# A change to a kernel

A Trainium2 kernel in raw Bass. Each change is traced through the code before it is run; then its result is given, and at the end why.

## The inputs

From the reference program:

~~~python
kernel_name = 'mk_recurrent_d1_jaxref_r8_937da6'
~~~

The reference program's inputs, by name, type and shape:

~~~text
L0_attn_x: float32 [8, 1024, 128]
L0_attn_x_proj_w: float32 [64, 128]
L0_attn_dt_proj_w: float32 [128, 32]
L0_attn_dt_proj_b: float32 [128]
L0_attn_A_log: float32 [128, 16]
L0_attn_D: float32 [128]
L0_attn_x_proj_b_w: float32 [64, 128]
L0_attn_dt_proj_b_w: float32 [128, 32]
L0_attn_dt_proj_b_b: float32 [128]
L0_attn_A_b_log: float32 [128, 16]
L0_attn_D_b: float32 [128]
L0_ffn_k0: bool [256, 512]
L0_ffn_k1: bool [512, 512]
L0_ffn_k2: bool [512, 128]
L0_ffn_s0: float32 []
L0_ffn_s1: float32 []
L0_ffn_s2: float32 []
~~~

## The kernel

This version passes the check below.

~~~python
from contextlib import ExitStack
import concourse.bass as bass
from concourse import mybir
F32 = mybir.dt.float32
F32R = mybir.dt.float32r
U8 = mybir.dt.uint8
ALU = mybir.AluOpType
ACT = mybir.ActivationFunctionType
P = 128
BANK = 512
EPS = 1e-5
EXP_AND_LN = "natural_log_exp_and_others"
LOG_SLACK = 7e-8
def after(eng, sem, count):
    if isinstance(count, int) and count <= 0:
        return
    eng.wait_ge(sem, count)
def build_scan_and_gate(nc, x, x_proj, dt_proj, dt_bias, A_log, D_skip, k0, k1, k2, scales, out):
    NB, L, D = x.shape
    S = A_log[0].shape[1]
    R = dt_proj[0].shape[1]
    F = k0.shape[1]
    CH = P // S
    GROUPS = D // CH
    UNITS = 2 * GROUPS
    HALVES = L // BANK
    TILES = L // P
    TH = TILES // HALVES
    FM = F // P
    QUADS = 4
    Q = P // QUADS
    PER_Q = GROUPS // QUADS
    NH = 4
    NCG = 8
    LEAD = 9
    assert D == P and F == BANK and HALVES == 2 and GROUPS == 16 and UNITS % NCG == 0
    def group(k):
        return PER_Q * (k % QUADS) + k // QUADS
    U = UNITS
    body = [
        (0, (9, 9, 9, 10), "net1", 2, 0), (0, (10, 10, 12, 12), "net1", 3, 0),
        (0, (12,), "net0", 0, 1), (0, (13,), "net0", 1, 1), (0, (13,), "net0", 2, 1), (0, (13,), "net0", 3, 1),
        (0, (14, 14, 16, 16), "net2", 0, 0), (1, (16,), "turn", 0, 0), (1, (16,), "turn", 0, 1),
        (0, (17, 17, 17, 18), "net1", 0, 1), (1, (18,), "delta", 0, 0), (1, (18,), "delta", 0, 1),
        (0, (20, 20, 20, 21), "net1", 1, 1), (0, (21, 21, 22, 22), "net1", 2, 1),
        (0, (24, 24, 24, 25), "net1", 3, 1), (1, (25,), "B", 0, 0), (1, (25,), "B", 0, 1),
        (1, (26,), "C", 0, 0), (1, (26,), "C", 0, 1), (0, (28, 28, 28, 29), "net2", 0, 1),
        (1, (29,), "net0", 0, 0), (1, (29,), "net0", 1, 0), (1, (30,), "net0", 2, 0), (1, (30,), "net0", 3, 0),
        (1, (U, U, U, U + 1), "net1", 0, 0), (1, (U + 1,), "delta", 1, 0), (1, (U + 1,), "delta", 1, 1),
        (1, (U + 2, U + 2, U + 4, U + 4), "net1", 1, 0), (1, (U + 4,), "B", 1, 0), (1, (U + 5,), "B", 1, 1),
        (0, (U + 6,), "store", 0, 0), (0, (U + 6,), "store", 0, 1),
        (1, (U + 8,), "C", 1, 0), (1, (U + 8,), "C", 1, 1)]
    start = [step for step in body if step[0] == 1]
    end = [step for step in body if step[0] == 0]
    SETUP = 3
    with ExitStack() as ctx:
        def sb(name, shape, dt=F32):
            return ctx.enter_context(nc.sbuf_tensor(name, shape, dt))
        def sem(name):
            return ctx.enter_context(nc.semaphore(name))
        ident = sb("ident", [P, P])
        spread = sb("spread", [P, GROUPS // 2, P], F32R)
        gather = sb("gather", [P, PER_Q, Q])
        skip_diag = sb("skip_diag", [P, P])
        w0 = sb("w0", [P, F])
        w1 = sb("w1", [P, FM, F])
        w2 = sb("w2", [P, FM, D])
        k0_sb = sb("k0_sb", [P, 2, F], U8)
        k1_sb = sb("k1_sb", [P, FM, F], U8)
        k2_sb = sb("k2_sb", [P, FM, D], U8)
        xp_sb = sb("xp_sb", [R + 2 * S, 2, D])
        dt_sb = sb("dt_sb", [D, 2, R])
        dtT = sb("dtT", [R, 2, D])
        w_delta = sb("w_delta", [D, 2, D])
        w_B = sb("w_B", [D, 2, P])
        w_C = sb("w_C", [D, 2, P])
        neg_A = sb("neg_A", [P, 2, GROUPS])
        a_nat = sb("a_nat", [GROUPS, 2, P])
        a_in = sb("a_in", [P, 2, GROUPS])
        bias_dt = sb("bias_dt", [D, 2])
        skips = sb("skips", [D, 3])
        s_in = sb("s_in", [P, 3])
        s_net = sb("s_net", [P, 3])
        eps = sb("eps", [P, 1])
        x_in = sb("x_in", [P, TILES, D])
        x_res = sb("x_res", [P, TILES, D])
        xnT = sb("xnT", [D, L])
        stats = sb("stats", [P, TILES, 6])
        moments = sb("moments", [P, TILES, 2])
        rough = sb("rough", [P, TILES])
        newton = sb("newton", [P, TILES])
        rstd = sb("rstd", [P, TILES])
        shift = sb("shift", [P, TILES])
        h1 = sb("h1", [P, FM, BANK])
        h2 = sb("h2", [P, FM, BANK])
        gate = sb("gate", [D, L])
        gated = sb("gated", [D, L])
        x_out = sb("x_out", [P, TILES, D])
        ez = sb("ez", [D, L])
        small = sb("small", [D, L])
        delta = sb("delta", [D, L])
        pos = sb("pos", [D, L])
        hi = [sb("delta_hi", [D, L], F32R), sb("u_hi", [D, L], F32R)]
        lo = [sb("delta_lo", [D, L], F32R), sb("u_lo", [D, L], F32R)]
        stack = [[sb(f"{n}_stack{d}", [P, 2, L], F32R) for n in ("delta", "u")] for d in range(2)]
        B_rep = [sb(f"B_rep{d}", [P, L]) for d in range(2)]
        C_rep = [sb(f"C_rep{d}", [P, L]) for d in range(2)]
        a = sb("a", [P, 2, L])
        h = sb("h", [P, NH, L])
        ch = sb("ch", [P, NCG, L])
        d_rep = ctx.enter_context(nc.psum_tensor("d_rep", [P, L], F32))
        u_rep = ctx.enter_context(nc.psum_tensor("u_rep", [P, L], F32))
        y = ctx.enter_context(nc.psum_tensor("y", [P, L], F32))
        work = [ctx.enter_context(nc.psum_tensor(f"work{n}", [P, BANK], F32)) for n in range(2)]
        small_loaded = sem("small_loaded")
        nets_loaded = sem("nets_loaded")
        x_loaded = sem("x_loaded")
        moved = sem("moved")
        ident_zero = sem("ident_zero")
        ident_ready = sem("ident_ready")
        spread_zero = sem("spread_zero")
        spread_built = sem("spread_built")
        gather_ones = sem("gather_ones")
        gather_cut = sem("gather_cut")
        gather_ready = sem("gather_ready")
        const_ready = sem("const_ready")
        dve_step = sem("dve_step")
        act_step = sem("act_step")
        work_full = [sem(f"work_full{n}") for n in range(2)]
        setup_taken = [sem(f"setup_taken{n}") for n in range(2)]
        moments_ready = sem("moments_ready")
        stats_ready = sem("stats_ready")
        log_var_ready = sem("log_var_ready")
        rough_ready = sem("rough_ready")
        newton_step = sem("newton_step")
        xn_ready = sem("xn_ready")
        xnT_ready = sem("xnT_ready")
        z_taken = sem("z_taken")
        e_ready = sem("e_ready")
        ln_ready = sem("ln_ready")
        slope_ready = sem("slope_ready")
        small_ready = sem("small_ready")
        log1p_ready = sem("log1p_ready")
        delta_ready = sem("delta_ready")
        u_ready = sem("u_ready")
        hi_ready = [sem("delta_hi_ready"), sem("u_hi_ready")]
        lo_ready = [sem("delta_lo_ready"), sem("u_lo_ready")]
        stacked = [sem("delta_stacked"), sem("u_stacked")]
        B_ready = sem("B_ready")
        C_ready = sem("C_ready")
        h1_ready = sem("h1_ready")
        h2_ready = sem("h2_ready")
        net_out = sem("net_out")
        gate_ready = sem("gate_ready")
        d_rep_ready = sem("d_rep_ready")
        a_ready = sem("a_ready")
        u_rep_ready = sem("u_rep_ready")
        bx_ready = sem("bx_ready")
        h_ready = sem("h_ready")
        ch_ready = sem("ch_ready")
        summed = sem("summed")
        gated_ready = sem("gated_ready")
        out_ready = sem("out_ready")
        def cols(half):
            return slice(half * BANK, (half + 1) * BANK)
        def taken(i, ahead, units, step, arg, half):
            b = i + ahead
            if step in ("net0", "net1"):
                return (h1_ready if step == "net0" else h2_ready), FM * (HALVES * b + half) + arg + 1
            if step in ("delta", "B", "C"):
                return {"delta": z_taken, "B": B_ready, "C": C_ready}[step], HALVES * (2 * b + arg) + half + 1
            return {"turn": xnT_ready, "net2": net_out, "store": out_ready}[step], HALVES * b + half + 1
        class Section:
            def __init__(self, steps, first, per_batch=0):
                self.steps, self.first, self.per_batch = steps, first, per_batch
            def parts(self, unit, i):
                for p, (ahead, units, step, arg, half) in enumerate(self.steps):
                    for t, u in enumerate(units):
                        if u == unit:
                            yield i + ahead, step, arg, half, (self.first + p) % 2, p, t
            def results(self, unit, i):
                for p, (ahead, units, step, arg, half) in enumerate(self.steps):
                    if units[-1] == unit:
                        n = self.first + p
                        yield i + ahead, step, arg, half, n % 2, n // 2 + i * (self.per_batch // 2)
        assert len(body) % 2 == 0
        opening = Section(start, SETUP)
        looped = Section(body, SETUP + len(start), len(body))
        closing = Section(end, SETUP + len(start) + (NB - 1) * len(body))
        block = ctx.enter_context(nc.Block())
        @block.sync
        def _(sp):
            def load_x(b):
                after(sp, xnT_ready, HALVES * b)
                sp.dma_start(x_in[:], x[b].rearrange("(j p) d -> p j d", p=P)).then_inc(x_loaded, 16)
            def load_residual(b):
                sp.dma_start(x_res[:], x[b].rearrange("(j p) d -> p j d", p=P)).then_inc(moved, 16)
            def stack_parts(b, d):
                for n in range(2):
                    after(sp, hi_ready[n], 2 * b + d + 1)
                    after(sp, lo_ready[n], 2 * b + d + 1)
                    for t in range(2):
                        rows = slice(t * P // 2, (t + 1) * P // 2)
                        sp.dma_start(stack[d][n][0:P // 2, t, :].bitcast(F32), hi[n][rows, :].bitcast(F32))\
                            .then_inc(stacked[n], 16)
                        sp.dma_start(stack[d][n][P // 2:P, t, :].bitcast(F32), lo[n][rows, :].bitcast(F32))\
                            .then_inc(stacked[n], 16)
            def store(b):
                for half in range(HALVES):
                    after(sp, out_ready, HALVES * b + half + 1)
                    sp.dma_start(out[b, half * BANK:(half + 1) * BANK, :].rearrange("(j p) d -> p j d", p=P),
                                 x_out[:, half * TH:(half + 1) * TH, :]).then_inc(moved, 16)
            load_x(0)
            for d in range(2):
                sp.dma_start(xp_sb[:, d, :], x_proj[d]).then_inc(small_loaded, 16)
                sp.dma_start(dt_sb[:, d, :], dt_proj[d]).then_inc(small_loaded, 16)
                sp.dma_start(bias_dt[:, d:d + 1], dt_bias[d].rearrange("(p a) -> p a", a=1)).then_inc(small_loaded, 16)
                sp.dma_start(skips[:, d:d + 1], D_skip[d].rearrange("(p a) -> p a", a=1)).then_inc(small_loaded, 16)
                sp.dma_start(a_nat[:, d, :], A_log[d].rearrange("(g c) s -> g (c s)", c=CH)).then_inc(small_loaded, 16)
            for n in range(3):
                sp.dma_start(s_in[:, n:n + 1], scales[n].partition_broadcast(P)).then_inc(small_loaded, 16)
            sp.dma_start(k0_sb[:], k0.rearrange("(t p) n -> p t n", p=P)).then_inc(nets_loaded, 16)
            sp.dma_start(k1_sb[:], k1.rearrange("(t p) n -> p t n", p=P)).then_inc(nets_loaded, 16)
            sp.dma_start(k2_sb[:], k2.rearrange("(t p) n -> p t n", p=P)).then_inc(nets_loaded, 16)
            stack_parts(0, 0)
            with sp.Fori(0, NB - 1) as i:
                load_x(i + 1)
                stack_parts(i, 1)
                load_residual(i)
                stack_parts(i + 1, 0)
                store(i)
            stack_parts(NB - 1, 1)
            load_residual(NB - 1)
            store(NB - 1)
            sp.wait_ge(moved, 16 * (1 + HALVES) * NB)
        @block.gpsimd
        def _(pool):
            pool.memset(ident[:], 0.0).then_inc(ident_zero, 1)
            pool.wait_ge(ident_zero, 1)
            pool.affine_select(out=ident[:], in_=ident[:], compare_op=ALU.not_equal, fill=1.0, base=0,
                               pattern=[[-1, P]], channel_multiplier=1).then_inc(ident_ready, 1)
            flat = a[:, 0, :]
            pool.memset(flat, 0.0).then_inc(spread_zero, 1)
            for n in range(2):
                pool.wait_ge(spread_zero, n + 1)
                pool.affine_select(out=flat.rearrange("p (g c s) -> p g c s", g=GROUPS // 2, s=S),
                                   in_=flat.rearrange("p (g c s) -> p g c s", g=GROUPS // 2, s=S),
                                   compare_op=ALU.not_equal, fill=1.0, base=-n * P // 2,
                                   pattern=[[-CH, GROUPS // 2], [-1, CH], [0, S]],
                                   channel_multiplier=1).then_inc(spread_built if n else spread_zero, 1)
            pool.memset(gather[:], 1.0).then_inc(gather_ones, 1)
            pool.wait_ge(gather_ones, 1)
            pool.affine_select(out=gather[:], in_=gather[:], compare_op=ALU.is_ge, fill=0.0, base=0,
                               pattern=[[S * CH, PER_Q], [-S, Q]], channel_multiplier=1).then_inc(gather_cut, 1)
            pool.wait_ge(gather_cut, 1)
            pool.affine_select(out=gather[:], in_=gather[:], compare_op=ALU.is_ge, fill=0.0, base=S - 1,
                               pattern=[[-S * CH, PER_Q], [S, Q]], channel_multiplier=-1).then_inc(gather_ready, 1)
            def small_log1p(phase):
                pool.tensor_scalar(small[:], ez[:], -0.5, 1.0, ALU.mult, ALU.add).then_inc(slope_ready, 1)
                after(pool, slope_ready, phase + 1)
                pool.tensor_tensor(small[:], small[:], ez[:], ALU.mult).then_inc(small_ready, 1)
            def softplus(phase):
                after(pool, log1p_ready, phase + 1)
                pool.tensor_tensor(delta[:], delta[:], pos[:], ALU.add).then_inc(delta_ready, 1)
            def times_C(b, s):
                n = UNITS * b + s
                after(pool, h_ready, n + 1)
                after(pool, summed, UNITS // QUADS * b + (s - NCG) // QUADS + 1)
                if s % GROUPS == 0:
                    after(pool, C_ready, HALVES * (2 * b + s // GROUPS + 1))
                pool.tensor_tensor(ch[:, s % NCG, :], h[:, s % NH, :], C_rep[s // GROUPS][:], ALU.mult)\
                    .then_inc(ch_ready, 1)
            def units(i, first, last, now=True, following=True):
                for s in range(first, last):
                    if s in (20, UNITS + 3) and following:
                        phase = 2 * (i + 1) + s // UNITS
                        after(pool, e_ready, phase + 1)
                        after(pool, log1p_ready, phase)
                    if (now and s <= UNITS) or (following and s > UNITS):
                        times_C(*((i, s - 1) if s <= UNITS else (i + 1, s - 1 - UNITS)))
                    if s == 20 and following:
                        small_log1p(2 * (i + 1))
                    if s == 23 and following:
                        softplus(2 * (i + 1))
                    if s == UNITS + 3 and following:
                        small_log1p(2 * (i + 1) + 1)
                    if s == UNITS + 6 and following:
                        softplus(2 * (i + 1) + 1)
            units(-1, LEAD, UNITS + LEAD, now=False)
            with pool.Fori(0, NB - 1) as i:
                units(i, LEAD, UNITS + LEAD)
            units(NB - 1, LEAD, UNITS + 1, following=False)
        @block.scalar
        def _(act):
            act.preload_act_table_set(EXP_AND_LN)
            act.wait_ge(small_loaded, 16 * 13)
            act.wait_ge(setup_taken[1], 1)
            act.activation(neg_A[:], a_in[:], ACT.Exp).then_inc(act_step, 1)
            act.wait_ge(act_step, 1)
            act.mul(neg_A[:], neg_A[:], -1.0).then_inc(act_step, 1)
            act.mul(s_net[:, 0:1], s_in[:, 0:1], 4.0).then_inc(act_step, 1)
            act.mul(s_net[:, 1:2], s_in[:, 1:2], 2.0).then_inc(act_step, 1)
            act.mul(s_net[:, 2:3], s_in[:, 2:3], 1.0).then_inc(act_step, 1)
            act.wait_ge(act_step, 5)
            act.wait_ge(spread_built, 1)
            act.copy(spread[:].rearrange("p g m -> p (g m)"), a[:, 0, :]).then_inc(const_ready, 1)
            act.wait_ge(const_ready, 1)
            def decay(b, s):
                n = UNITS * b + s
                k = s % GROUPS
                after(act, d_rep_ready, n + 1)
                after(act, h_ready, n - 1)
                act.activation(a[:, s % 2, :], d_rep[:], ACT.Exp,
                               scale=neg_A[:, s // GROUPS, group(k):group(k) + 1]).then_inc(a_ready, 1)
            def evacuate(b, step, arg, half, bank, use):
                after(act, work_full[bank], use + 1)
                src = work[bank]
                if step == "turn":
                    after(act, u_ready, 2 * b)
                    act.copy(xnT[:, cols(half)], src[:]).then_inc(xnT_ready, 1)
                elif step == "delta":
                    phase = 2 * b + arg
                    after(act, hi_ready[1], phase)
                    after(act, lo_ready[1], phase)
                    after(act, small_ready, phase)
                    act.activation(ez[:, cols(half)], src[:], ACT.Abs, bias=bias_dt[:, arg:arg + 1])
                    act.activation(pos[:, cols(half)], src[:], ACT.Relu, bias=bias_dt[:, arg:arg + 1])\
                        .then_inc(z_taken, 1)
                elif step == "B":
                    act.copy(B_rep[arg][:, cols(half)], src[:]).then_inc(B_ready, 1)
                elif step == "C":
                    act.copy(C_rep[arg][:, cols(half)], src[:]).then_inc(C_ready, 1)
                elif step == "net0":
                    act.activation(h1[:, arg, :], src[:], ACT.Relu, scale=s_net[:, 0:1]).then_inc(h1_ready, 1)
                elif step == "net1":
                    act.activation(h2[:, arg, :], src[:], ACT.Relu, scale=s_net[:, 1:2]).then_inc(h2_ready, 1)
                elif step == "net2":
                    if half == 0:
                        act.copy(gate[:, cols(0)], src[:]).then_inc(net_out, 1)
                    else:
                        act.activation(gate[:, cols(1)], src[:], ACT.Silu, scale=s_net[:, 2:3]).then_inc(net_out, 1)
                        after(act, net_out, HALVES * b + 1)
                        act.activation(gate[:, cols(0)], gate[:, cols(0)], ACT.Silu, scale=s_net[:, 2:3])\
                            .then_inc(gate_ready, 1)
                        act.preload_act_table_set(EXP_AND_LN)
            def rough_rstd(b):
                after(act, moments_ready, b + 1)
                act.activation(rough[:], moments[:, :, 1], ACT.Ln, bias=eps[:, 0:1]).then_inc(log_var_ready, 1)
                after(act, log_var_ready, b + 1)
                act.activation(rough[:], rough[:], ACT.Exp, scale=-0.5).then_inc(rough_ready, 1)
            def normalise(b):
                after(act, newton_step, 4 * (b + 1))
                for j in range(TILES):
                    last = act.activation(x_in[:, j, :], x_in[:, j, :], ACT.Identity, scale=rstd[:, j:j + 1],
                                          bias=shift[:, j:j + 1])
                last.then_inc(xn_ready, 1)
            def log_of(phase):
                after(act, z_taken, HALVES * (phase + 1))
                act.activation(ez[:], ez[:], ACT.Exp, scale=-1.0).then_inc(e_ready, 1)
                after(act, e_ready, phase + 1)
                after(act, lo_ready[0], phase)
                after(act, u_ready, phase)
                act.activation(delta[:], ez[:], ACT.Ln, bias=1.0).then_inc(ln_ready, 1)
            def high(n, phase):
                after(act, delta_ready if n == 0 else u_ready, phase + 1)
                after(act, stacked[n], 64 * phase)
                act.copy(hi[n][:], (delta if n == 0 else pos)[:]).then_inc(hi_ready[n], 1)
            def units(i, sec, first, last, now=True, following=True):
                for s in range(first, last):
                    b, u = (i, s) if s < UNITS else (i + 1, s - UNITS)
                    if (now and s < UNITS) or (following and s >= UNITS):
                        decay(b, u)
                    for b, step, arg, half, bank, use in sec.results(s, i):
                        if step != "store":
                            evacuate(b, step, arg, half, bank, use)
                    if s == 11 and following:
                        rough_rstd(i + 1)
                    if s == 13 and following:
                        normalise(i + 1)
                    if s == 19 and following:
                        log_of(2 * (i + 1))
                    if s == 25 and following:
                        high(0, 2 * (i + 1))
                    if s == 26 and following:
                        high(1, 2 * (i + 1))
                    if s == UNITS + 2 and following:
                        log_of(2 * (i + 1) + 1)
                    if s == 10 and now:
                        high(0, 2 * i + 1)
                    if s == 11 and now:
                        high(1, 2 * i + 1)
            units(-1, opening, LEAD, UNITS + LEAD, now=False)
            with act.Fori(0, NB - 1) as i:
                units(i, looped, LEAD, UNITS + LEAD)
            units(NB - 1, closing, LEAD, UNITS, following=False)
        @block.vector
        def _(dve):
            dve.memset(eps[:], EPS).then_inc(dve_step, 1)
            dve.wait_ge(small_loaded, 16 * 13)
            dve.wait_ge(nets_loaded, 16 * 3)
            dve.tensor_tensor(w0[:], k0_sb[:, 0, :], k0_sb[:, 1, :], ALU.subtract).then_inc(dve_step, 1)
            dve.tensor_scalar(w1[:], k1_sb[:], 2.0, -1.0, ALU.mult, ALU.add).then_inc(dve_step, 1)
            dve.tensor_scalar(w2[:], k2_sb[:], 2.0, -1.0, ALU.mult, ALU.add).then_inc(dve_step, 1)
            dve.tensor_tensor(skips[:, 2:3], skips[:, 0:1], skips[:, 1:2], ALU.add).then_inc(dve_step, 1)
            dve.wait_ge(ident_ready, 1)
            dve.wait_ge(dve_step, 5)
            dve.tensor_scalar(skip_diag[:], ident[:], skips[:, 2:3], None, ALU.mult).then_inc(dve_step, 1)
            dve.wait_ge(work_full[0], 1)
            for d in range(2):
                for w, at in ((w_B, R), (w_C, R + S)):
                    src = work[0][:, d * (R + 2 * S) + at:d * (R + 2 * S) + at + S]
                    last = dve.tensor_copy(w[:, d, :].rearrange("p (c s) -> p c s", s=S),
                                           src.unsqueeze(1).to_broadcast([D, CH, S]))
            last.then_inc(setup_taken[0], 1)
            dve.wait_ge(work_full[1], 1)
            dve.tensor_copy(a_in[:].rearrange("p d g -> p (d g)"), work[1][:, 2 * D:2 * D + 2 * GROUPS])
            dve.tensor_copy(dtT[:].rearrange("r d m -> r (d m)"), work[1][0:R, 0:2 * D]).then_inc(setup_taken[1], 1)
            dve.wait_ge(work_full[0], 2)
            dve.tensor_copy(w_delta[:].rearrange("r d m -> r (d m)"), work[0][:, 0:2 * D]).then_inc(setup_taken[0], 1)
            def statistics(b):
                after(dve, x_loaded, 16 * (b + 1))
                for j in range(TILES):
                    last = dve.bn_stats(stats[:, j, :], x_in[:, j, :])
                last.then_inc(stats_ready, 1)
            def aggregate():
                for j in range(TILES):
                    last = dve.bn_aggr(moments[:, j, :], stats[:, j, :])
                last.then_inc(moments_ready, 1)
            def inverse(b):
                after(dve, rough_ready, b + 1)
                dve.scalar_tensor_tensor(out=newton[:], in0=moments[:, :, 1], scalar=EPS, in1=rough[:],
                                         op0=ALU.add, op1=ALU.mult).then_inc(newton_step, 1)
                after(dve, newton_step, 4 * b + 1)
                dve.scalar_tensor_tensor(out=newton[:], in0=newton[:], scalar=-0.5, in1=rough[:],
                                         op0=ALU.mult, op1=ALU.mult).then_inc(newton_step, 1)
                after(dve, newton_step, 4 * b + 2)
                dve.scalar_tensor_tensor(out=rstd[:], in0=newton[:], scalar=1.5, in1=rough[:],
                                         op0=ALU.add, op1=ALU.mult).then_inc(newton_step, 1)
                after(dve, newton_step, 4 * b + 3)
                dve.scalar_tensor_tensor(out=shift[:], in0=moments[:, :, 0], scalar=-1.0, in1=rstd[:],
                                         op0=ALU.mult, op1=ALU.mult).then_inc(newton_step, 1)
            def log1p(phase):
                after(dve, ln_ready, phase + 1)
                after(dve, small_ready, phase + 1)
                dve.scalar_tensor_tensor(out=delta[:], in0=delta[:], scalar=-LOG_SLACK, in1=small[:],
                                         op0=ALU.add, op1=ALU.max).then_inc(log1p_ready, 1)
            def delta_times_x(b, phase):
                after(dve, delta_ready, phase + 1)
                after(dve, xnT_ready, HALVES * (b + 1))
                dve.tensor_tensor(pos[:], delta[:], xnT[:], ALU.mult).then_inc(u_ready, 1)
            def low(n, phase):
                after(dve, hi_ready[n], phase + 1)
                dve.tensor_tensor(lo[n][:], (delta if n == 0 else pos)[:], hi[n][:].bitcast(F32), ALU.subtract)\
                    .then_inc(lo_ready[n], 1)
            def input_term(b, s):
                n = UNITS * b + s
                after(dve, u_rep_ready, n + 1)
                if s % GROUPS == 0:
                    after(dve, B_ready, HALVES * (2 * b + s // GROUPS + 1))
                after(dve, ch_ready, n - NH + 1)
                dve.tensor_tensor(h[:, s % NH, :], u_rep[:], B_rep[s // GROUPS][:], ALU.mult).then_inc(bx_ready, 1)
            def scan(b, s):
                n = UNITS * b + s
                after(dve, bx_ready, n + 1)
                after(dve, a_ready, n + 1)
                t = slice(None) if s < GROUPS else slice(None, None, -1)
                dve.tensor_tensor_scan(h[:, s % NH, t], a[:, s % 2, t], h[:, s % NH, t], 0.0, ALU.mult, ALU.add)\
                    .then_inc(h_ready, 1)
            def gate_y(b):
                after(dve, summed, UNITS // QUADS * (b + 1))
                after(dve, gate_ready, b + 1)
                dve.tensor_tensor(gated[:], y[:], gate[:], ALU.mult).then_inc(gated_ready, 1)
            def add_residual(b, half, bank, use):
                after(dve, work_full[bank], use + 1)
                after(dve, moved, 16 * (1 + HALVES) * b + 16)
                dve.tensor_tensor(x_out[:, half * TH:(half + 1) * TH, :],
                                  work[bank][:].rearrange("p (j d) -> p j d", d=D),
                                  x_res[:, half * TH:(half + 1) * TH, :], ALU.add).then_inc(out_ready, 1)
            def units(i, sec, first, last, now=True, following=True):
                for s in range(first, last):
                    if s == 10 and following:
                        after(dve, stats_ready, i + 2)
                        after(dve, xn_ready, i + 1)
                    if (now and s < UNITS) or (following and s >= UNITS):
                        input_term(*((i, s) if s < UNITS else (i + 1, s - UNITS)))
                    if (now and s <= UNITS) or (following and s > UNITS):
                        scan(*((i, s - 1) if s <= UNITS else (i + 1, s - 1 - UNITS)))
                    if s == 9 and following:
                        statistics(i + 1)
                    if s == 10 and following:
                        aggregate()
                    if s == 12 and following:
                        inverse(i + 1)
                    if s == 22 and following:
                        log1p(2 * (i + 1))
                    if s == 25 and following:
                        delta_times_x(i + 1, 2 * (i + 1))
                    if s == 26 and following:
                        low(0, 2 * (i + 1))
                    if s == 27 and following:
                        low(1, 2 * (i + 1))
                    if s == UNITS + 5 and following:
                        log1p(2 * (i + 1) + 1)
                    if s == 10 and now:
                        delta_times_x(i, 2 * i + 1)
                    if s == 11 and now:
                        low(0, 2 * i + 1)
                    if s == 12 and now:
                        low(1, 2 * i + 1)
                    if s == UNITS + 4 and now:
                        gate_y(i)
                    for b, step, arg, half, bank, use in sec.results(s, i):
                        if step == "store":
                            add_residual(b, half, bank, use)
            units(-1, opening, LEAD, UNITS + LEAD, now=False)
            with dve.Fori(0, NB - 1) as i:
                units(i, looped, LEAD, UNITS + LEAD)
            units(NB - 1, closing, LEAD, UNITS + LEAD, following=False)
        @block.tensor
        def _(pe):
            pe.wait_ge(small_loaded, 16 * 13)
            pe.wait_ge(ident_ready, 1)
            W = R + 2 * S
            for d in range(2):
                last = pe.transpose(work[0][:, d * W:(d + 1) * W], xp_sb[:, d, :], ident[0:W, 0:W])
            last.then_inc(work_full[0], 1)
            for d in range(2):
                last = pe.transpose(work[1][0:R, d * D:(d + 1) * D], dt_sb[:, d, :], ident[:])
            for d in range(2):
                last = pe.transpose(work[1][:, 2 * D + d * GROUPS:2 * D + (d + 1) * GROUPS], a_nat[:, d, :],
                                    ident[0:GROUPS, 0:GROUPS])
            last.then_inc(work_full[1], 1)
            pe.wait_ge(setup_taken[0], 1)
            pe.wait_ge(setup_taken[1], 1)
            for d in range(2):
                last = pe.matmul(work[0][:, d * D:(d + 1) * D], xp_sb[0:R, d, :], dtT[:, d, :],
                                 start=True, stop=True)
            last.then_inc(work_full[0], 1)
            pe.wait_ge(dve_step, 6)
            pe.wait_ge(const_ready, 1)
            pe.wait_ge(gather_ready, 1)
            def selected(s):
                d, g = s // GROUPS, group(s % GROUPS)
                return d, g // (GROUPS // 2), spread[:, g % (GROUPS // 2), :]
            def replicate_delta(b, s):
                n = UNITS * b + s
                d, t, sel = selected(s)
                if s % GROUPS == 0:
                    after(pe, stacked[0], 64 * (2 * b + d + 1))
                after(pe, a_ready, n)
                for half in range(HALVES):
                    last = pe.matmul(d_rep[:, cols(half)], sel, stack[d][0][:, t, cols(half)],
                                     start=True, stop=True)
                last.then_inc(d_rep_ready, 1)
            def replicate_u(b, s):
                n = UNITS * b + s
                d, t, sel = selected(s)
                if s % GROUPS == 0:
                    after(pe, stacked[1], 64 * (2 * b + d + 1))
                after(pe, bx_ready, n)
                for half in range(HALVES):
                    last = pe.matmul(u_rep[:, cols(half)], sel, stack[d][1][:, t, cols(half)],
                                     start=True, stop=True)
                last.then_inc(u_rep_ready, 1)
            def sum_states(b, s):
                n = UNITS * b + s
                after(pe, ch_ready, n + 1)
                for half in range(HALVES):
                    for q in range(QUADS):
                        last = pe.matmul(y[q * Q:(q + 1) * Q, cols(half)], gather[:, (s % GROUPS) // QUADS, :],
                                         ch[:, (s - QUADS + 1 + q) % NCG, cols(half)], start=False,
                                         stop=(s == UNITS - 1), skip_group_check=True)
                last.then_inc(summed, 1)
            def skip_term(b):
                after(pe, gated_ready, b)
                for half in range(HALVES):
                    pe.matmul(y[:, cols(half)], skip_diag[:], xnT[:, cols(half)], start=True, stop=False,
                              skip_group_check=True)
            def bank_free(sec, i, p):
                if p >= 2:
                    after(pe, *taken(i, *sec.steps[p - 2]))
                elif sec is opening:
                    after(pe, setup_taken[(SETUP + p) % 2], 1 + p)
                else:
                    after(pe, *taken(i - 1, *body[p - 2]))
            def background(b, step, arg, half, bank, t):
                dst = work[bank]
                if step == "turn":
                    if half == 0:
                        after(pe, xn_ready, b + 1)
                    for j in range(TH):
                        last = pe.transpose(dst[:, j * P:(j + 1) * P], x_in[:, half * TH + j, :], ident[:])
                elif step in ("delta", "B", "C"):
                    if step == "delta" and arg == 0 and half == 0:
                        after(pe, xnT_ready, HALVES * (b + 1))
                    w = {"delta": w_delta, "B": w_B, "C": w_C}[step]
                    last = pe.matmul(dst[:], w[:, arg, :], xnT[:, cols(half)], start=True, stop=True)
                elif step == "net0":
                    last = pe.matmul(dst[:], w0[:, arg * P:(arg + 1) * P], xnT[:, cols(half)],
                                     start=True, stop=True)
                elif step == "net1":
                    if t == 0 and arg == 0:
                        after(pe, h1_ready, FM * (HALVES * b + half + 1))
                    last = pe.matmul(dst[:], w1[:, t, arg * P:(arg + 1) * P], h1[:, t, :],
                                     start=(t == 0), stop=(t == FM - 1))
                    if t < FM - 1:
                        return
                elif step == "net2":
                    if t == 0:
                        after(pe, h2_ready, FM * (HALVES * b + half + 1))
                    last = pe.matmul(dst[:], w2[:, t, :], h2[:, t, :], start=(t == 0), stop=(t == FM - 1))
                    if t < FM - 1:
                        return
                elif step == "store":
                    after(pe, gated_ready, b + 1)
                    for j in range(TH):
                        last = pe.transpose(dst[:, j * P:(j + 1) * P], gated[:, (half * TH + j) * P:(half * TH + j + 1) * P],
                                            ident[:])
                last.then_inc(work_full[bank], 1)
            def units(i, sec, first, last, now=True, following=True):
                for s in range(first, last):
                    if (now and s < UNITS) or (following and s >= UNITS):
                        replicate_u(*((i, s) if s < UNITS else (i + 1, s - UNITS)))
                    if s % QUADS == 3 and (now and s - 4 < UNITS or following and s - 4 >= UNITS):
                        sum_states(*((i, s - 4) if s - 4 < UNITS else (i + 1, s - 4 - UNITS)))
                    if s == UNITS + 6 and following:
                        skip_term(i + 1)
                    for b, step, arg, half, bank, p, t in sec.parts(s, i):
                        if t == 0:
                            bank_free(sec, i, p)
                        background(b, step, arg, half, bank, t)
                    if (now and s + 1 < UNITS) or (following and s + 1 >= UNITS):
                        replicate_delta(*((i, s + 1) if s + 1 < UNITS else (i + 1, s + 1 - UNITS)))
            units(-1, opening, LEAD, UNITS + LEAD, now=False)
            with pe.Fori(0, NB - 1) as i:
                units(i, looped, LEAD, UNITS + LEAD)
            units(NB - 1, closing, LEAD, UNITS + LEAD, following=False)
_PAIRS = ("x_proj", "dt_proj", "dt_bias", "A_log", "D_skip")
def kernel(**inputs):
    import numpy as np
    import concourse.bacc as bacc
    from concourse.bass_utils import run_bass_kernel_spmd
    a = {k: np.ascontiguousarray(v) for k, v in inputs.items()}
    arrays = {
        "x": a["L0_attn_x"],
        "x_proj0": a["L0_attn_x_proj_w"], "x_proj1": a["L0_attn_x_proj_b_w"],
        "dt_proj0": a["L0_attn_dt_proj_w"], "dt_proj1": a["L0_attn_dt_proj_b_w"],
        "dt_bias0": a["L0_attn_dt_proj_b"], "dt_bias1": a["L0_attn_dt_proj_b_b"],
        "A_log0": a["L0_attn_A_log"], "A_log1": a["L0_attn_A_b_log"],
        "D_skip0": a["L0_attn_D"], "D_skip1": a["L0_attn_D_b"],
        "k0": a["L0_ffn_k0"], "k1": a["L0_ffn_k1"],
        "k2": a["L0_ffn_k2"],
        "s0": a["L0_ffn_s0"].reshape(1, 1), "s1": a["L0_ffn_s1"].reshape(1, 1),
        "s2": a["L0_ffn_s2"].reshape(1, 1),
    }
    nc = bacc.Bacc("TRN2", target_bir_lowering=False, num_devices=1)
    ap = {n: nc.dram_tensor(f"in_{n}", v.shape, mybir.dt.from_np(v.dtype), kind="ExternalInput").ap()
          for n, v in arrays.items()}
    out = nc.dram_tensor("out", a["L0_attn_x"].shape, F32, kind="ExternalOutput").ap()
    pairs = [[ap[n + "0"], ap[n + "1"]] for n in _PAIRS]
    build_scan_and_gate(nc, ap["x"], *pairs, ap["k0"], ap["k1"], ap["k2"], [ap["s0"], ap["s1"], ap["s2"]], out)
    r = run_bass_kernel_spmd(nc, [{f"in_{n}": v for n, v in arrays.items()}], core_ids=[0])
    return r.results[0]["out"]
~~~

## The check

Each version is built for the chip and then run in the instruction-level simulator with its race detector on. The run must end, and the outputs must be finite and agree with the reference within bounds. A version can fail by a data race, a semaphore race, a deadlock, NaN or inf, wrong values, a read of memory that it has not written, or a refusal by the build. The simulator fills memory that was never written with NaN and refuses most reads of bytes that still belong to an earlier tile.

## Change 1, to the kernel above

~~~diff
--- before.py
+++ after.py
@@ -38,16 +38,16 @@
         return PER_Q * (k % QUADS) + k // QUADS
     U = UNITS
     body = [
-        (0, (9, 9, 9, 10), "net1", 2, 0), (0, (10, 10, 12, 12), "net1", 3, 0),
-        (0, (12,), "net0", 0, 1), (0, (13,), "net0", 1, 1), (0, (13,), "net0", 2, 1), (0, (13,), "net0", 3, 1),
-        (0, (14, 14, 16, 16), "net2", 0, 0), (1, (16,), "turn", 0, 0), (1, (16,), "turn", 0, 1),
-        (0, (17, 17, 17, 18), "net1", 0, 1), (1, (18,), "delta", 0, 0), (1, (18,), "delta", 0, 1),
-        (0, (20, 20, 20, 21), "net1", 1, 1), (0, (21, 21, 22, 22), "net1", 2, 1),
-        (0, (24, 24, 24, 25), "net1", 3, 1), (1, (25,), "B", 0, 0), (1, (25,), "B", 0, 1),
-        (1, (26,), "C", 0, 0), (1, (26,), "C", 0, 1), (0, (28, 28, 28, 29), "net2", 0, 1),
-        (1, (29,), "net0", 0, 0), (1, (29,), "net0", 1, 0), (1, (30,), "net0", 2, 0), (1, (30,), "net0", 3, 0),
-        (1, (U, U, U, U + 1), "net1", 0, 0), (1, (U + 1,), "delta", 1, 0), (1, (U + 1,), "delta", 1, 1),
-        (1, (U + 2, U + 2, U + 4, U + 4), "net1", 1, 0), (1, (U + 4,), "B", 1, 0), (1, (U + 5,), "B", 1, 1),
+        (0, (9, 9, 9, 9), "net1", 2, 0), (0, (10, 10, 10, 10), "net1", 3, 0),
+        (0, (12, 12, 13, 13), "net2", 0, 0), (0, (14,), "net0", 0, 1), (0, (14,), "net0", 1, 1),
+        (0, (16,), "net0", 2, 1), (0, (16,), "net0", 3, 1), (1, (17,), "turn", 0, 0), (1, (17,), "turn", 0, 1),
+        (1, (18,), "delta", 0, 0), (1, (18,), "delta", 0, 1), (1, (20,), "B", 0, 0), (1, (20,), "B", 0, 1),
+        (0, (21, 21, 21, 21), "net1", 0, 1), (0, (22, 22, 22, 22), "net1", 1, 1),
+        (0, (24, 24, 24, 24), "net1", 2, 1), (0, (25, 25, 25, 25), "net1", 3, 1),
+        (1, (26,), "C", 0, 0), (1, (26,), "C", 0, 1), (0, (28, 28, 29, 29), "net2", 0, 1),
+        (1, (30,), "net0", 0, 0), (1, (30,), "net0", 1, 0), (1, (U,), "net0", 2, 0), (1, (U,), "net0", 3, 0),
+        (1, (U + 1,), "delta", 1, 0), (1, (U + 1,), "delta", 1, 1), (1, (U + 2,), "B", 1, 0), (1, (U + 2,), "B", 1, 1),
+        (1, (U + 4, U + 4, U + 4, U + 4), "net1", 0, 0), (1, (U + 5, U + 5, U + 5, U + 5), "net1", 1, 0),
         (0, (U + 6,), "store", 0, 0), (0, (U + 6,), "store", 0, 1),
         (1, (U + 8,), "C", 1, 0), (1, (U + 8,), "C", 1, 1)]
     start = [step for step in body if step[0] == 1]
@@ -63,7 +63,7 @@
         gather = sb("gather", [P, PER_Q, Q])
         skip_diag = sb("skip_diag", [P, P])
         w0 = sb("w0", [P, F])
-        w1 = sb("w1", [P, FM, F])
+        w1 = sb("w1", [P, FM, F], F32R)
         w2 = sb("w2", [P, FM, D])
         k0_sb = sb("k0_sb", [P, 2, F], U8)
         k1_sb = sb("k1_sb", [P, FM, F], U8)
@@ -91,11 +91,10 @@
         newton = sb("newton", [P, TILES])
         rstd = sb("rstd", [P, TILES])
         shift = sb("shift", [P, TILES])
-        h1 = sb("h1", [P, FM, BANK])
-        h2 = sb("h2", [P, FM, BANK])
+        h1_lo = sb("h1_lo", [P, FM, BANK], F32R)
+        h1_hi = sb("h1_hi", [P, FM, BANK], F32R)
+        hidden = sb("hidden", [P, FM, BANK])
         gate = sb("gate", [D, L])
-        gated = sb("gated", [D, L])
-        x_out = sb("x_out", [P, TILES, D])
         ez = sb("ez", [D, L])
         small = sb("small", [D, L])
         delta = sb("delta", [D, L])
@@ -149,6 +148,7 @@
         B_ready = sem("B_ready")
         C_ready = sem("C_ready")
         h1_ready = sem("h1_ready")
+        h1_lo_ready = sem("h1_lo_ready")
         h2_ready = sem("h2_ready")
         net_out = sem("net_out")
         gate_ready = sem("gate_ready")
@@ -194,6 +194,7 @@
                 after(sp, xnT_ready, HALVES * b)
                 sp.dma_start(x_in[:], x[b].rearrange("(j p) d -> p j d", p=P)).then_inc(x_loaded, 16)
             def load_residual(b):
+                after(sp, moved, 16 * (1 + HALVES) * b)
                 sp.dma_start(x_res[:], x[b].rearrange("(j p) d -> p j d", p=P)).then_inc(moved, 16)
             def stack_parts(b, d):
                 for n in range(2):
@@ -209,7 +210,7 @@
                 for half in range(HALVES):
                     after(sp, out_ready, HALVES * b + half + 1)
                     sp.dma_start(out[b, half * BANK:(half + 1) * BANK, :].rearrange("(j p) d -> p j d", p=P),
-                                 x_out[:, half * TH:(half + 1) * TH, :]).then_inc(moved, 16)
+                                 x_res[:, half * TH:(half + 1) * TH, :]).then_inc(moved, 16)
             load_x(0)
             for d in range(2):
                 sp.dma_start(xp_sb[:, d, :], x_proj[d]).then_inc(small_loaded, 16)
@@ -256,9 +257,13 @@
             pool.affine_select(out=gather[:], in_=gather[:], compare_op=ALU.is_ge, fill=0.0, base=S - 1,
                                pattern=[[-S * CH, PER_Q], [S, Q]], channel_multiplier=-1).then_inc(gather_ready, 1)
             def small_log1p(phase):
-                pool.tensor_scalar(small[:], ez[:], -0.5, 1.0, ALU.mult, ALU.add).then_inc(slope_ready, 1)
                 after(pool, slope_ready, phase + 1)
                 pool.tensor_tensor(small[:], small[:], ez[:], ALU.mult).then_inc(small_ready, 1)
+            def low_h1(b, part):
+                tiles = slice(part * FM // 2, (part + 1) * FM // 2)
+                after(pool, h1_ready, FM * HALVES * b + (part + 1) * FM // 2)
+                pool.tensor_tensor(h1_lo[:, tiles, :], hidden[:, tiles, :],
+                                   h1_hi[:, tiles, :].bitcast(F32), ALU.subtract).then_inc(h1_lo_ready, 1)
             def softplus(phase):
                 after(pool, log1p_ready, phase + 1)
                 pool.tensor_tensor(delta[:], delta[:], pos[:], ALU.add).then_inc(delta_ready, 1)
@@ -272,14 +277,12 @@
                     .then_inc(ch_ready, 1)
             def units(i, first, last, now=True, following=True):
                 for s in range(first, last):
-                    if s in (20, UNITS + 3) and following:
-                        phase = 2 * (i + 1) + s // UNITS
-                        after(pool, e_ready, phase + 1)
-                        after(pool, log1p_ready, phase)
                     if (now and s <= UNITS) or (following and s > UNITS):
                         times_C(*((i, s - 1) if s <= UNITS else (i + 1, s - 1 - UNITS)))
                     if s == 20 and following:
                         small_log1p(2 * (i + 1))
+                    if s in (UNITS, UNITS + 1) and following:
+                        low_h1(i + 1, s - UNITS)
                     if s == 23 and following:
                         softplus(2 * (i + 1))
                     if s == UNITS + 3 and following:
@@ -331,9 +334,10 @@
                 elif step == "C":
                     act.copy(C_rep[arg][:, cols(half)], src[:]).then_inc(C_ready, 1)
                 elif step == "net0":
-                    act.activation(h1[:, arg, :], src[:], ACT.Relu, scale=s_net[:, 0:1]).then_inc(h1_ready, 1)
+                    act.activation(hidden[:, arg, :], src[:], ACT.Relu, scale=s_net[:, 0:1])
+                    act.activation(h1_hi[:, arg, :], src[:], ACT.Relu, scale=s_net[:, 0:1]).then_inc(h1_ready, 1)
                 elif step == "net1":
-                    act.activation(h2[:, arg, :], src[:], ACT.Relu, scale=s_net[:, 1:2]).then_inc(h2_ready, 1)
+                    act.activation(hidden[:, arg, :], src[:], ACT.Relu, scale=s_net[:, 1:2]).then_inc(h2_ready, 1)
                 elif step == "net2":
                     if half == 0:
                         act.copy(gate[:, cols(0)], src[:]).then_inc(net_out, 1)
@@ -358,6 +362,8 @@
                 after(act, z_taken, HALVES * (phase + 1))
                 act.activation(ez[:], ez[:], ACT.Exp, scale=-1.0).then_inc(e_ready, 1)
                 after(act, e_ready, phase + 1)
+                after(act, log1p_ready, phase)
+                act.activation(small[:], ez[:], ACT.Identity, scale=-0.5, bias=1.0).then_inc(slope_ready, 1)
                 after(act, lo_ready[0], phase)
                 after(act, u_ready, phase)
                 act.activation(delta[:], ez[:], ACT.Ln, bias=1.0).then_inc(ln_ready, 1)
@@ -466,14 +472,18 @@
                 t = slice(None) if s < GROUPS else slice(None, None, -1)
                 dve.tensor_tensor_scan(h[:, s % NH, t], a[:, s % 2, t], h[:, s % NH, t], 0.0, ALU.mult, ALU.add)\
                     .then_inc(h_ready, 1)
+            def low_h1(b):
+                after(dve, h1_ready, FM * HALVES * (b + 1))
+                dve.tensor_tensor(h1_lo[:], hidden[:], h1_hi[:].bitcast(F32), ALU.subtract)\
+                    .then_inc(h1_lo_ready, 2)
             def gate_y(b):
                 after(dve, summed, UNITS // QUADS * (b + 1))
                 after(dve, gate_ready, b + 1)
-                dve.tensor_tensor(gated[:], y[:], gate[:], ALU.mult).then_inc(gated_ready, 1)
+                dve.tensor_tensor(gate[:], y[:], gate[:], ALU.mult).then_inc(gated_ready, 1)
             def add_residual(b, half, bank, use):
                 after(dve, work_full[bank], use + 1)
                 after(dve, moved, 16 * (1 + HALVES) * b + 16)
-                dve.tensor_tensor(x_out[:, half * TH:(half + 1) * TH, :],
+                dve.tensor_tensor(x_res[:, half * TH:(half + 1) * TH, :],
                                   work[bank][:].rearrange("p (j d) -> p j d", d=D),
                                   x_res[:, half * TH:(half + 1) * TH, :], ALU.add).then_inc(out_ready, 1)
             def units(i, sec, first, last, now=True, following=True):
@@ -499,6 +509,8 @@
                         low(0, 2 * (i + 1))
                     if s == 27 and following:
                         low(1, 2 * (i + 1))
+                    if s == 18 and now:
+                        low_h1(i)
                     if s == UNITS + 5 and following:
                         log1p(2 * (i + 1) + 1)
                     if s == 10 and now:
@@ -600,21 +612,22 @@
                                      start=True, stop=True)
                 elif step == "net1":
                     if t == 0 and arg == 0:
-                        after(pe, h1_ready, FM * (HALVES * b + half + 1))
-                    last = pe.matmul(dst[:], w1[:, t, arg * P:(arg + 1) * P], h1[:, t, :],
-                                     start=(t == 0), stop=(t == FM - 1))
+                        after(pe, h1_lo_ready, 2 * (HALVES * b + half + 1))
+                    for part in (h1_hi, h1_lo):
+                        last = pe.matmul(dst[:], w1[:, t, arg * P:(arg + 1) * P], part[:, t, :],
+                                         start=(t == 0 and part is h1_hi), stop=(t == FM - 1 and part is h1_lo))
                     if t < FM - 1:
                         return
                 elif step == "net2":
                     if t == 0:
                         after(pe, h2_ready, FM * (HALVES * b + half + 1))
-                    last = pe.matmul(dst[:], w2[:, t, :], h2[:, t, :], start=(t == 0), stop=(t == FM - 1))
+                    last = pe.matmul(dst[:], w2[:, t, :], hidden[:, t, :], start=(t == 0), stop=(t == FM - 1))
                     if t < FM - 1:
                         return
                 elif step == "store":
                     after(pe, gated_ready, b + 1)
                     for j in range(TH):
-                        last = pe.transpose(dst[:, j * P:(j + 1) * P], gated[:, (half * TH + j) * P:(half * TH + j + 1) * P],
+                        last = pe.transpose(dst[:, j * P:(j + 1) * P], gate[:, (half * TH + j) * P:(half * TH + j + 1) * P],
                                             ident[:])
                 last.then_inc(work_full[bank], 1)
             def units(i, sec, first, last, now=True, following=True):
~~~

### Trace

1. The diff, hunk by hunk.
- `body`: still 34 steps, 20 of them ahead 1; units and order move.
- `w1` becomes F32R.
- `h1`, `h2`, `gated`, `x_out` go; `h1_lo`, `h1_hi` (F32R) and `hidden` come; semaphore `h1_lo_ready` is added.
- SP: `load_residual` waits on `moved`; `store` reads `x_res`.
- Pool: the slope leaves `small_log1p`; `low_h1(b, part)` at s = U, U+1; the waits on `e_ready` and `log1p_ready` go.
- ACT: `net0` writes `hidden` and `h1_hi`, `net1` writes `hidden`; `log_of` writes `small`.
- DVE: `low_h1` at s = 18; `gate_y` and `add_residual` run in place.
- PE: `net1` does eight matmuls per result; `net2` reads `hidden`; `store` transposes `gate`.

2. Numbering the new body: 0,1 net1(2,3 half 0) at 9,10; 2 net2 half 0 at 12-13; 3-6 net0 half 1 at 14,14,16,16; 7,8 turn at 17; 9,10 delta at 18; 11,12 B at 20; 13-16 net1 half 1 at 21,22,24,25; 17,18 C at 26; 19 net2 half 1 at 28-29; 20-23 net0 half 0 at 30,30,U,U; 24,25 delta at U+1; 26,27 B at U+2; 28,29 net1 at U+4,U+5; 30,31 store at U+6; 32,33 C at U+8. `len(body)` is even, so the assert holds. The opening starts at 3, the loop at 23, the closing at 23 + 34(NB-1), so banks alternate without a break. Each counter named in `taken` rises in list order (h1: half 0 args 0..3, then half 1; h2 the same; B and z: arg 0, then arg 1).

3. Can PE wait for an evacuation that comes only later? `bank_free` looks two steps back. No unit starts more than two steps, and the two before it end in earlier units: 14 waits for 10 and 13, 18 for 17, 21 for 20, U+6 for U+4 and U+5. For p < 2 in the loop, `body[-2]` and `body[-1]` with i-1 and ahead 1 name C of batch i, evacuated at unit U+8. ACT at unit s needs only d_rep from PE unit s-1 and scan s-2. No cycle arises here.

4. The B copies move from 25 to 20 and from U+4/U+5 to U+2, with no wait of their own on readers. Can `B_rep[0]` be overwritten while input terms 0..15 still read it? ACT's `after(act, h_ready, n - 1)` at unit 20 demands 19 scans, so scan 18 is done, and every input term through 15 finished before its scan via `bx_ready`. At U+2 the count is 33, so scan 32 is done and input term 31 with it. Closed.

5. `turn` at 17 overwrites `xnT`, which net0 half 1 still reads at 14 and 16. ACT evacuates those four steps before evacuating the turn, after `work_full`, so the reads are over. The DVE reader is held by `after(act, u_ready, 2 * b)`.

6. `hidden` has two roles. net0 half 0 of batch b fills it at 30 and U. Pool part 0 waits for `h1_ready` 8b+2, part 1 for 8b+4, and they raise `h1_lo_ready` to 4b+1 and 4b+2. PE net1 arg 0 waits for `2 * (HALVES * b + half + 1)` = 4b+2, so both Pool reads of `hidden` end before any net1 result exists and before ACT overwrites a slice. net2 reads at 12-13, and ACT evacuates net2 before writing net0 half 1 at 14. For half 1, DVE waits for 8b+8, adds 2 to reach 4b+4, and PE waits for 4b+4 at 21. net2 half 1 is evacuated at 29, before net0 writes at 30. All orders hold.

7. `h1_hi` and `h1_lo`: net0 half 1 writes `h1_hi` after net1 half 0 was evacuated at 10; net0 half 0 writes it after 25. Both writers of `h1_lo` wait on `h1_ready`, which ACT raises after those same evacuations. First reads follow writes: Pool runs at s = U and U+1 in the opening with b = 0, and DVE runs at 18 for every i, closing included.

8. Is `h1_lo_ready`, raised by Pool and by DVE, a semaphore race? DVE's +2 needs net0 half 1 of batch b, which PE issues after net1 has passed its wait for 4b+2. Pool's next +1 needs net0 half 0 of b+1, after PE passed 4b+4. The increments form one chain, so each wait is met by one set of increments only.

9. Deadlock by the new waits: PE at U+4 needs Pool U+1; Pool U+1 needs scan(0) at DVE U+1, `summed` 8i+7 (PE unit 31), and ACT's net0 at U. DVE at 18 needs ACT 16, which needs scan 14 and PE 16. DVE input term (i+1, 4) needs Pool's product 0, done at U+1 before the subtraction. No edge returns.

10. `small`: ACT now waits `log1p_ready` ≥ phase, so DVE's last read and Pool's last write (before `small_ready`) are over. Identity follows the `e_ready` wait, so `ez` is complete. Pool waits `slope_ready` phase+1, which covers both `ez` and `small`; the removed waits are thereby carried over. The next `ez` write at delta waits `small_ready`. Phase 1: ACT at U+2 needs log1p from DVE 22. Closed.

11. `gate` in place: the next writer is ACT's net2 copy at 13 of the following batch. Before it ACT has waited on `work_full` for C 1 at U+8 on both banks, counts above those of the two stores, so the transposes are done. The Trainium skill states on the TensorE page that matmuls complete in program order. PE reads after `gated_ready`.

12. `x_res` in place: load b waits `moved` ≥ 48b, all earlier loads and stores. The add waits 48b+16, which only this load can supply, as the first store of b needs `out_ready` from that add. SP issued store b-1 earlier, so it does not block itself. The total 48·NB is unchanged.

13. Legality and values: `w1` is ±1, exact in F32R. Each matmul pairs F32R with F32R, N = 512, one bank, start only on the first of eight and stop on the last. `h1_hi` is written by ACT as F32R, and `h1_lo` by DVE and Pool as F32R output from F32 inputs in SBUF. The skill gives no rule against a Pool write of that type; that leaves a small doubt. hi plus lo restores nearly all bits of h1. Space: three 8 KiB buffers replace two, and two 4 KiB ones go: net zero.

14. No fault was found. The riskiest new access is ACT's overwrite of `hidden` by net1, closed by `after(pe, h1_lo_ready, 2 * (HALVES * b + half + 1))`. The version is expected to pass, with the Pool output in F32R as the remaining uncertainty.

Verdict before the run: it passes the check (chance of passing: 85 in 100).

### Result

The version passed the check.

## Why change 1 passed

A near version failed with a data race:

~~~text
RaceCondition: Single-core race (core 0)
READ(xnT) without proper synchronization with prior op WRITE(xnT) which is Activation instruction #90, but this READ is only synchronized with Activation instructions through #89.
Prior Instruction I-748 : ACT TensorCopy wait:S[u_ready]>=R[Activation_tmp_742] out=[dt.float32@xnT_set+512:[[1024, 128], [1, 512]]] in=[dt.float32@work1_set:[[512, 128], [1, 512]]]  update:S[xnT_ready]++1
[cut]
~~~

From that version to this one:

~~~diff
--- before.py
+++ after.py
@@ -41,5 +41,5 @@
         (0, (9, 9, 9, 9), "net1", 2, 0), (0, (10, 10, 10, 10), "net1", 3, 0),
         (0, (12, 12, 13, 13), "net2", 0, 0), (0, (14,), "net0", 0, 1), (0, (14,), "net0", 1, 1),
-        (1, (16,), "turn", 0, 0), (1, (16,), "turn", 0, 1), (0, (17,), "net0", 2, 1), (0, (17,), "net0", 3, 1),
+        (0, (16,), "net0", 2, 1), (0, (16,), "net0", 3, 1), (1, (17,), "turn", 0, 0), (1, (17,), "turn", 0, 1),
         (1, (18,), "delta", 0, 0), (1, (18,), "delta", 0, 1), (1, (20,), "B", 0, 0), (1, (20,), "B", 0, 1),
         (0, (21, 21, 21, 21), "net1", 0, 1), (0, (22, 22, 22, 22), "net1", 1, 1),
~~~

The place most easily broken is `xnT`, which holds one batch. In the loop `turn` overwrites it with batch i+1 while net0 half 1 still needs batch i. Here net0 args 0 to 3 sit at 14, 14, 16, 16 and `turn` at 17, 17. PE therefore reads `xnT` for net0 before it issues the transposes, and the Trainium skill says matmuls start and complete in program order. ACT copies into `xnT` only after `after(act, work_full[bank], use + 1)`, whose increment hangs on those later transposes.

The near version put `turn` at 16 and net0 args 2 and 3 at 17. The message names the ACT copy into `xnT` columns from 512, the half 1 turn, and a read synchronized one instruction short of it. The reader is not printed; likely it is the net0 arg 2 matmul. Its `bank_free` looks two steps back, which there is `turn` half 0, so it waits for that copy but not for the half 1 copy. The deciding rule comes from the code, confirmed by the message: the last read of the old batch must precede the overwrite. Even with that pair ordered, args 2 and 3 would have read the next batch (not run).

On a chip. No chip run of this version is shown, and a pass in the simulator leaves that open.

The trace in hindsight. The forecast was right. Step 5 decided it: `turn` overwrites `xnT` only after ACT has evacuated the four net0 half 1 steps, which is exactly the order the near version lacks.

Step 3 is false in "ACT at unit s needs only d_rep from PE unit s-1 and scan s-2". That is `decay` alone; evacuations at unit s also wait for `work_full` from PE, and `log_of` and `high` wait on DVE, Pool or SP. The cycle argument survives, and step 9 supplies part of what is missing.

Recounted, 4b+2, 4b+4, 8i+7 and the net-zero space hold. The doubt in step 13 about a Pool output in F32R is settled for the build and simulator only.

To carry over. When steps of a software pipeline are reordered around a buffer that holds only one batch, check that every step reading the old batch comes before the step that overwrites it, and that a look-back of two steps really covers the write a reader depends on.
